# A change to a kernel

A Trainium2 kernel in raw Bass. Each change is traced through the code before it is run; then its result is given, and at the end why.

## The inputs

From the reference program:

~~~python
kernel_name = 'mk_decoder_postln_d1_seqx_r4_871be3'
~~~

The reference program's inputs, by name, type and shape:

~~~text
x: float32 [4, 1024, 256]
ctx_1024: float32 [4, 154, 256]
L0_attn_Wq: float32 [16, 256, 64]
L0_attn_Wk: float32 [16, 256, 64]
L0_attn_Wv: float32 [16, 256, 64]
L0_attn_Wp: float32 [1024, 256]
L0_attn_bp: float32 [256]
L0_xattn_conv_w: float32 [4, 256, 256]
L0_xattn_conv_b: float32 [256]
L0_ffn_Wg: float32 [256, 8]
L0_ffn_W1: float32 [8, 256, 1024]
L0_ffn_W2: float32 [8, 1024, 256]
~~~

## The kernel

This version passes the check below. Parts that the changes do not touch are left out, as marked.

~~~python
import concourse.bass as bass
from concourse import mybir
from contextlib import ExitStack
F32 = mybir.dt.float32
F32R = mybir.dt.float32r
ACT = mybir.ActivationFunctionType
ALU = mybir.AluOpType
AX = mybir.AxisListType
P = 128
BANK = 512
EARLY_BATCHES = 2
HILO = 2
QK_BITES = 4
V_BITES = 4
IT_BITES = 2 * QK_BITES + V_BITES
Q0, Q1, K0, K1 = range(QK_BITES)
BITE_SLOTS = ((1, 2, 3, 5), (1, 2, 3, 5, 6, 7, 9, 10))
def bites_to(pair, of_it):
    return IT_BITES * of_it + (QK_BITES if pair == 0 else IT_BITES)
def v_bites_to(of_it):
    return IT_BITES * of_it + QK_BITES + V_BITES
def wait(eng, sem, value):
    if isinstance(value, int) and value <= 0:
        return
    eng.wait_ge(sem, value)
def wait_then(eng, sem, value, passed):
    wait(eng, sem, value)
    if not isinstance(value, int):
        eng.sem_inc(passed, 1)
def build_constants(nc, ctx):
    ident = ctx.enter_context(nc.sbuf_tensor("ident", [P, P], F32))
    ident_zeroed = ctx.enter_context(nc.semaphore("ident_zeroed"))
    ident_ready = ctx.enter_context(nc.semaphore("ident_ready"))
    passed = ctx.enter_context(nc.semaphore("passed"))
    return ident, ident_zeroed, ident_ready, passed
def build_attention(nc, x, xT_parts, Wq, Wk, Wv, o_dram, const, xT, qk_hi, qk_lo, early):
    B, _, _, KC, N = xT_parts.shape
    H, D, E = Wq.shape
    TILES = N // P
    HP = TILES
    CH = BANK // P
    PAIR_T = 2 * TILES
    IT_T = 2 * PAIR_T
    ITS = B * H // 4
    PER_BATCH = H // 4
    NT = ITS * IT_T
    PAIRS = 2 * ITS
    SCALE = E ** -0.5
    CHUNKS = NT // CH
    T_PAIRS = TILES // 2
    GROUPS = B * T_PAIRS
    ASM = 12
    assert 2 * E == P and HP == 8 and SCALE == 0.125
    ident, ident_zeroed, ident_ready, _ = const
    FIRST_WORK = [("x^T", g) for g in range(T_PAIRS)] + [("bite", k) for k in range(QK_BITES)]
    rest = iter(range(T_PAIRS, GROUPS))
    FIRST_WORK += [("x^T", next(rest)) for _ in range(T_PAIRS)]
    for k in range(V_BITES):
        FIRST_WORK.append(("bite", QK_BITES + k))
        FIRST_WORK += [("x^T", next(rest)) for _ in range((GROUPS - 2 * T_PAIRS) // V_BITES)]
    with ExitStack() as ctx:
        def sb(name, shape, dt=F32):
            return ctx.enter_context(nc.sbuf_tensor(name, shape, dt))
        def sem(name):
            return ctx.enter_context(nc.semaphore(name))
        w_raw = sb("w_raw", [P, 2, KC, 2 * E])
        w_hi = sb("w_hi", [P, 2, KC, 2 * E], F32R)
        w_lo = sb("w_lo", [P, 2, KC, 2 * E], F32R)
        wv_raw = sb("wv_raw", [P, KC, 4 * E])
        wv_hi = sb("wv_hi", [P, KC, 4 * E], F32R)
        wv_lo = sb("wv_lo", [P, KC, 4 * E], F32R)
        q_st = sb("q_st", [P, 2, 2, N], F32R)
        k_hh = sb("k_hh", [P, 2, 2, N], F32R)
        k_ll = sb("k_ll", [P, 2, 2, N], F32R)
        v_st = sb("v_st", [P, 3, HP, 2, HILO, E], F32R)
        probs = sb("probs", [P, 2, N])
        pT_hi = sb("pT_hi", [P, 2, HP, BANK], F32R)
        pT_lo = sb("pT_lo", [P, 2, HP, BANK], F32R)
        oT = sb("oT", [P, 2, BANK])
        o_sum = sb("o_sum", [P, CH, E])
        o_out = sb("o_out", [P, 2, TILES, 2 * E])
        neg_max = sb("neg_max", [P, 4])
        row_sum = sb("row_sum", [P, IT_T])
        inv_sum = sb("inv_sum", [P, CH])
        scores = [ctx.enter_context(nc.psum_tensor(f"scores{i}", [P, N], F32)) for i in range(2)]
        pT_ps = [ctx.enter_context(nc.psum_tensor(f"pT_ps{i}", [P, CH, P], F32)) for i in range(2)]
        av_ps = ctx.enter_context(nc.psum_tensor("av_ps", [P, BANK], F32))
        misc_ps = ctx.enter_context(nc.psum_tensor("misc_ps", [P, BANK], F32))
        x_tok = [buf.rearrange("p (t d) -> p t d", d=D)
                 for buf in (probs[:, :, :].rearrange("p a n -> p (a n)"),
                             o_out[:, :, :, :].rearrange("p a t e -> p (a t e)"))]
        def xT_place(b):
            if b == 0:
                return xT[:, 0], xT[:, 1]
            if b == 3:
                return q_st[:, 1], k_hh[:, 1]
            both = (pT_lo[:, b - 1].rearrange("p m n -> p (m n)")
                    .rearrange("p (a k n) -> p a k n", a=HILO, k=KC))
            return both[:, 0], both[:, 1]
        FIRST_BANKS = (misc_ps, av_ps)
        xT_ps = [bank[:, 0:BANK].rearrange("p (k n) -> p k n", k=KC) for bank in scores]
        x_in = [sem(f"x_in{b}") for b in range(B)]
        x_half_in = sem("x_half_in")
        x_transposed = sem("x_transposed")
        xT_high_done = sem("xT_high_done")
# ... lines 106 to 114 left out
        xT_loaded = sem("xT_loaded")
        qk_laid = sem("qk_laid")
        scores_ready = sem("scores_ready")
        max_ready = sem("max_ready")
# ... lines 119 to 122 left out
        av_ready = sem("av_ready")
        oT_done = sem("oT_done")
        fold_ready = sem("fold_ready")
        fold_read = sem("fold_read")
        inv_done = sem("inv_done")
# ... lines 128 to 133 left out
        def run(eng, slot):
            for tt in range(IT_T):
                slot(0, tt)
            with eng.Fori(1, ITS - 1) as it:
                for tt in range(IT_T):
                    slot(it, tt)
            for tt in range(IT_T):
                slot(ITS - 1, tt)
            for tt in range(IT_T, IT_T + CH + 2):
                slot(ITS - 1, tt)
        def exists(it, tt, ahead=0):
            return not (isinstance(it, int) and it == ITS - 1 and tt + ahead >= IT_T)
        def bite_of(pair, u):
            return BITE_SLOTS[pair].index(u) if u in BITE_SLOTS[pair] else None
        def bites_before(it, pair, u):
            return bites_to(pair, it) + (V_BITES if pair == 0 else 0) + sum(x < u for x in BITE_SLOTS[pair])
        def v_view(bank):
            return bank[:, :].rearrange("p (m a h e) -> p a m h e", m=2, a=2, h=2)
        def v_part(k, part):
            mts = slice(2 * (k - QK_BITES), 2 * (k - QK_BITES) + 2)
            return v_st[:, 0:2, mts, :, part, :]
        @block.sync
        def _(sp):
            def load_w(g, head):
                wait_then(sp, w_split, g, const[3])
                for i, w in enumerate((Wq, Wk)):
                    for k in range(KC):
                        sp.dma_start(w_raw[:, i, k, :].rearrange("p (h e) -> p h e", h=2),
                                     w[bass.ds(head, 2), k * P:(k + 1) * P, :].rearrange("h d e -> d h e")
                                     ).then_inc(w_loaded, 16)
            def load_wv(it, head):
                wait_then(sp, wv_split, it, const[3])
                for k in range(KC):
                    sp.dma_start(wv_raw[:, k, :].rearrange("p (h e) -> p h e", h=4),
                                 Wv[bass.ds(head, 4), k * P:(k + 1) * P, :].rearrange("h d e -> d h e")
                                 ).then_inc(wv_loaded, 16)
            def move_v(it):
                wait_then(sp, bite_lo_done, v_bites_to(it), const[3])
                wait(sp, av_ready, 8 * it)
                sp.dma_start(v_st[:, 2].rearrange("p m h a e -> p (m h a e)").bitcast(F32),
                             v_st[:, 1].rearrange("p m h a e -> p (m h a e)").bitcast(F32)).then_inc(v_moved, 16)
            def load_xT(batch):
                sp.dma_start(xT[:, :, :, :].rearrange("p a k n -> p (a k n)").bitcast(F32),
                             xT_parts[bass.ds(batch, 1)].rearrange("b p a k n -> p (b a k n)")
                             ).then_inc(xT_loaded, 16)
            def lay_out(g, par, bites):
                wait_then(sp, bite_lo_done, bites, const[3])
                wait(sp, scores_ready, PAIR_T * (g - 1))
                lay_out_q(par)
                lay_out_k(par)
            lo, hi = slice(0, E), slice(E, P)
            def lay_out_q(par):
                for h in range(2):
                    rows = slice(h * E, (h + 1) * E)
                    for dst, src in ((q_st[lo, par, h], qk_hi[rows, 0]), (q_st[hi, par, h], qk_lo[rows, 0])):
                        sp.dma_start(dst.bitcast(F32), src.bitcast(F32)).then_inc(qk_laid, 16)
            def lay_out_k(par):
                for h in range(2):
                    rows = slice(h * E, (h + 1) * E)
                    for buf, src in ((k_hh, qk_hi[rows, 1]), (k_ll, qk_lo[rows, 1])):
                        for half in (lo, hi):
                            sp.dma_start(buf[half, par, h].bitcast(F32), src.bitcast(F32)).then_inc(qk_laid, 16)
            def store_o(g, par, batch, head):
                wait_then(sp, o_done, 4 * (g + 1), const[3])
                sp.dma_start(o_dram[bass.ds(batch, 1), :, bass.ds(head * E, 2 * E)]
                             .rearrange("b (t p) n -> p (b t) n", p=P), o_out[:, par]).then_inc(o_stored, 16)
            def step(it, s):
                g = 2 * it + s
                final = isinstance(it, int) and it == ITS - 1
                if not final:
                    nxt = it + 1
# ... lines 205 to 220 left out
            def store_xT(b):
                sp.wait_ge(xT_low_done, T_PAIRS * (b + 1))
                for part in range(HILO):
                    sp.dma_start(xT_parts[b, :, part], xT_place(b)[part].bitcast(F32)).then_inc(xT_stored[b], 16)
            def load_x(b):
                wait(sp, x_transposed, T_PAIRS * (b - 1))
                sp.dma_start(x_tok[b % 2], x[b].rearrange("(t p) d -> p t d", p=P)).then_inc(x_in[b], 16)
            half = TILES // 2
            x_rows = x[0].rearrange("(t p) d -> p t d", p=P)
            sp.dma_start(x_tok[0][:, 0:half], x_rows[:, 0:half]).then_inc(x_half_in, 16)
            load_w(0, 0)
            sp.dma_start(x_tok[0][:, half:], x_rows[:, half:]).then_inc(x_in[0], 16)
            load_wv(0, 0)
            load_x(1)
# ... lines 235 to 250 left out
            for s in range(2):
                step(ITS - 1, s)
            sp.wait_ge(qk_laid, 16 * ASM * PAIRS)
            early.load_wp(sp)
            sp.wait_ge(o_stored, 16 * (PAIRS - 1))
# ... lines 256 to 260 left out
        def _(pool):
            def split_w(g, read):
                wait(pool, w_loaded, 4 * 16 * (g + 1))
                wait_then(pool, bite_ready, read, const[3])
                pool.tensor_copy(w_hi[:, :, :, :], w_raw[:, :, :, :]).then_inc(w_split_hi, 1)
                wait(pool, w_split_hi, g + 1)
                pool.tensor_tensor(w_lo[:, :, :, :], w_raw[:, :, :, :], w_hi[:, :, :, :].bitcast(F32),
                                   ALU.subtract).then_inc(w_split, 1)
            def split_wv(it):
                wait(pool, wv_loaded, 2 * 16 * (it + 1))
                wait_then(pool, bite_ready, v_bites_to(it - 1), const[3])
                pool.tensor_copy(wv_hi[:, :, :], wv_raw[:, :, :]).then_inc(wv_split_hi, 1)
                wait(pool, wv_split_hi, it + 1)
                pool.tensor_tensor(wv_lo[:, :, :], wv_raw[:, :, :], wv_hi[:, :, :].bitcast(F32),
                                   ALU.subtract).then_inc(wv_split, 1)
            def step(it):
                split_w(2 * it + 2, bites_to(1, it))
                split_wv(it + 1)
                split_w(2 * it + 3, bites_to(0, it + 1))
            pool.memset(ident[:, :], 0.0).then_inc(ident_zeroed, 1)
            pool.wait_ge(ident_zeroed, 1)
            pool.affine_select(out=ident[:, :], in_=ident[:, :], compare_op=ALU.not_equal, fill=1.0,
                               base=0, pattern=[[-1, P]], channel_multiplier=1).then_inc(ident_ready, 1)
            split_w(0, 0)
# ... lines 285 to 291 left out
        def _(pe):
            def misc_free(folds, bites):
                wait(pe, fold_read, folds)
                wait(pe, bite_lo_done, bites)
            def bite(g, k, of_it, bank):
                if k < QK_BITES:
                    wait(pe, w_split, g + 1)
                    i, c = divmod(k, 2)
                    cols = slice(c * BANK, (c + 1) * BANK)
                    for n, (w, part) in enumerate(((w_hi, 0), (w_lo, 0), (w_hi, 1))):
                        for kc in range(KC):
                            last = pe.matmul(bank[:, :], w[:, i, kc, :], xT[:, part, kc, cols],
                                             start=(n == 0 and kc == 0), stop=(n == 2 and kc == KC - 1))
                else:
# ... lines 306 to 313 left out
                last.then_inc(bite_ready, 1)
            def score(it, tt):
                T = it * IT_T + tt
                pair, u = divmod(tt, PAIR_T)
                h, j = divmod(u, TILES)
                par = pair % 2
                if u == 0:
                    wait(pe, qk_laid, 16 * ASM * ((T // PAIR_T if isinstance(T, int) else 2 * it + pair) + 1))
                wait(pe, probs_ready, T - 1)
                q = q_st[:, par, h, j * P:(j + 1) * P]
                for c in range(N // BANK):
                    cols = slice(c * BANK, (c + 1) * BANK)
                    pe.matmul(scores[tt % 2][:, cols], q, k_hh[:, par, h, cols], start=True, stop=False)
                    last = pe.matmul(scores[tt % 2][:, cols], q, k_ll[:, par, h, cols], start=False, stop=True)
                last.then_inc(scores_ready, 1)
            def slot(it, tt):
                T = it * IT_T + tt
                pair, u = divmod(tt, PAIR_T)
                first = isinstance(it, int) and it == 0
                if exists(it, tt, 2):
                    score(it, tt + 2)
                if exists(it, tt):
                    wait(pe, probs_ready, T + 1)
                    for half in range(2):
                        wait(pe, pT_lo_done, 2 * T + half - 1)
                        for m in range(CH):
                            mt = half * CH + m
                            last = pe.transpose(pT_ps[half][:, m, :], probs[:, tt % 2, mt * P:(mt + 1) * P],
                                                ident[:, :])
                        last.then_inc(pT_ready, 1)
                if (not first or tt >= CH) and exists(it, tt, -CH):
                    c, part = it * (IT_T // CH) + tt // CH - 1, tt % CH
                    cpar, ch = (tt // CH - 1) % 2, (tt // CH - 1) % 8
                    vpar, h = divmod(ch // 2, 2)
                    if part == 0:
                        wait(pe, pT_lo_done, 2 * CH * (c + 1))
                        wait(pe, oT_done, c)
                        of_it, of_pair = divmod((tt // CH - 1) // 4, 2)
                        if of_pair == 0:
                            wait(pe, bite_lo_done, v_bites_to(it + of_it))
                        else:
                            wait(pe, v_moved, 16 * (it + of_it + 1))
                    for mt in (2 * part, 2 * part + 1):
                        v = v_st[:, 2 * vpar, mt, h].rearrange("p a e -> p (a e)")
                        pe.matmul(av_ps[:, :], v, pT_hi[:, cpar, mt, :], start=(mt == 0), stop=False)
                        last = pe.matmul(av_ps[:, :], v, pT_lo[:, cpar, mt, :], start=False, stop=(mt == HP - 1))
                    if part == CH - 1:
                        last.then_inc(av_ready, 1)
                folds = it * (IT_T // CH) + tt // CH - 1
                k = bite_of(pair, u) if pair < 2 else None
                if k is not None and exists(it, tt, PAIR_T):
                    wait(pe, xT_loaded, 16 * (it + pair))
                    misc_free(folds, bites_before(it, pair, u))
                    bite(2 * it + pair + 1, k, it + pair, misc_ps)
                if tt % CH == 0 and (not first or tt >= 2 * CH) and exists(it, tt, -2 * CH):
                    f = folds - 1
                    wait(pe, oT_done, f + 1)
                    if exists(it, tt, PAIR_T):
                        done = bites_before(it, pair, u)
                    else:
                        done = bites_to(1, it)
                    misc_free(f, done)
                    for m in range(CH):
                        last = pe.transpose(misc_ps[:, m * P:(m + 1) * P],
                                            oT[:, (tt // CH) % 2, m * P:(m + 1) * P], ident[:, :])
                    last.then_inc(fold_ready, 1)
            pe.wait_ge(ident_ready, 1)
            for kind, n in FIRST_WORK:
                if kind == "bite":
                    pe.wait_ge(xT_low_done, T_PAIRS)
                    wait(pe, bite_lo_done, n - 1)
                    bite(0, n, 0, FIRST_BANKS[n % 2])
                else:
                    b, i = divmod(n, T_PAIRS)
# ... lines 388 to 392 left out
                    for t in range(2):
                        for k in range(KC):
                            last = pe.transpose(xT_ps[n % 2][:, k, t * P:(t + 1) * P],
                                                x_tok[b % 2][:, 2 * i + t, k * P:(k + 1) * P], ident[:, :])
                    last.then_inc(x_transposed, 1)
            pe.wait_ge(xT_low_done, GROUPS)
# ... lines 399 to 402 left out
        def _(act):
            def bite_hi(g, k, of_it, before, bank):
                wait(act, bite_ready, before + 1)
                if k < QK_BITES:
                    i, c = divmod(k, 2)
                    wait(act, qk_laid, 16 * ASM * g)
                    act.activation(qk_hi[:, i, c * BANK:(c + 1) * BANK], bank[:, :], ACT.Copy,
                                   scale=SCALE if i == 0 else 1.0).then_inc(bite_hi_done, 1)
                else:
                    wait(act, av_ready, 8 * of_it - 4)
                    wait(act, v_moved, 16 * of_it)
                    act.activation(v_part(k, 0), v_view(bank), ACT.Copy).then_inc(bite_hi_done, 1)
            def exp(it, tt):
                T = it * IT_T + tt
                wait(act, max_ready, T + 1)
                wait(act, pT_ready, 2 * (T - 1))
                act.activation(probs[:, tt % 2, :], scores[tt % 2][:, :], ACT.Exp,
                               bias=neg_max[:, tt % 4:tt % 4 + 1],
                               accum_out=row_sum[:, tt % IT_T:tt % IT_T + 1]).then_inc(probs_ready, 1)
            def slot(it, tt):
                T = it * IT_T + tt
                pair, u = divmod(tt, PAIR_T)
                first = isinstance(it, int) and it == 0
                k = bite_of(pair, u - 1) if pair < 2 else None
                if k is not None and exists(it, tt, PAIR_T):
                    bite_hi(2 * it + pair + 1, k, it + pair, bites_before(it, pair, u - 1), misc_ps)
                if tt % CH == 0 and (not first or tt >= 2 * CH) and exists(it, tt, -2 * CH):
                    c = it * (IT_T // CH) + tt // CH - 2
                    wait(act, av_ready, c + 1)
                    wait(act, fold_ready, c - 1)
                    act.activation(oT[:, (tt // CH) % 2, :], av_ps[:, :], ACT.Copy).then_inc(oT_done, 1)
                if isinstance(it, int) and it == ITS - 1 and tt == IT_T - CH:
                    act.wait_ge(bite_ready, bites_to(1, it))
                    early.split_wp_high(act)
                if exists(it, tt, 1):
                    exp(it, tt + 1)
                if exists(it, tt):
                    c = it * (IT_T // CH) + tt // CH
                    if tt % CH == 0:
                        wait(act, av_ready, c - 1)
                    for half in range(2):
                        wait(act, pT_ready, 2 * T + half + 1)
                        act.activation(pT_hi[:, (tt // CH) % 2, half * CH:(half + 1) * CH,
                                             (tt % CH) * P:(tt % CH + 1) * P],
                                       pT_ps[half][:, :, :], ACT.Copy).then_inc(pT_hi_done, 1)
            for kind, n in FIRST_WORK:
                if kind == "bite":
                    bite_hi(0, n, 0, n, FIRST_BANKS[n % 2])
                else:
                    b, i = divmod(n, T_PAIRS)
                    act.wait_ge(x_transposed, n + 1)
                    act.activation(xT_place(b)[0][:, :, i * 2 * P:(i + 1) * 2 * P], xT_ps[n % 2], ACT.Copy
                                   ).then_inc(xT_high_done, 1)
            exp(0, 0)
            run(act, slot)
        @block.vector
        def _(dve):
            def bite_lo(k, before, bank):
                wait(dve, bite_hi_done, before + 1)
                if k < QK_BITES:
                    i, c = divmod(k, 2)
                    cols = slice(c * BANK, (c + 1) * BANK)
                    dve.scalar_tensor_tensor(out=qk_lo[:, i, cols], in0=bank[:, :],
                                             scalar=SCALE if i == 0 else 1.0, in1=qk_hi[:, i, cols].bitcast(F32),
                                             op0=ALU.mult, op1=ALU.subtract).then_inc(bite_lo_done, 1)
                else:
                    dve.tensor_tensor(v_part(k, 1), v_view(bank), v_part(k, 0).bitcast(F32), ALU.subtract
                                      ).then_inc(bite_lo_done, 1)
            def maximum(it, tt):
                T = it * IT_T + tt
                wait(dve, scores_ready, T + 1)
                dve.tensor_reduce(neg_max[:, tt % 4:tt % 4 + 1], scores[tt % 2][:, :], AX.X, ALU.max,
                                  negate=True).then_inc(max_ready, 1)
            def slot(it, tt):
                T = it * IT_T + tt
                pair, u = divmod(tt, PAIR_T)
                first = isinstance(it, int) and it == 0
                k = bite_of(pair, u - 1) if pair < 2 else None
                if k is not None and exists(it, tt, PAIR_T):
                    bite_lo(k, bites_before(it, pair, u - 1), misc_ps)
                if tt % CH == 1 and (not first or tt >= 2 * CH) and exists(it, tt, -2 * CH - 1):
                    ft = tt // CH - 2
                    f = it * (IT_T // CH) + ft
                    fpair, ch = divmod(ft % (IT_T // CH), 4)
                    h, half = divmod(ch, 2)
                    sums = (ft * CH) % IT_T
                    wait(dve, o_done, f)
                    dve.reciprocal(inv_sum[:, :], row_sum[:, sums:sums + CH]).then_inc(inv_done, 1)
                    wait(dve, fold_ready, f + 1)
                    dve.tensor_reduce(o_sum[:, :, :], misc_ps[:, :].rearrange("p (m a e) -> p m e a", m=CH, a=2),
                                      AX.X, ALU.add).then_inc(fold_read, 1)
                    wait(dve, inv_done, f + 1)
                    wait(dve, fold_read, f + 1)
                    if ch == 0:
                        wait(dve, o_stored, 16 * (2 * it + (ft // 4) - 1))
                    dve.tensor_tensor(o_out[:, fpair, half * CH:(half + 1) * CH, h * E:(h + 1) * E],
                                      o_sum[:, :, :], inv_sum[:, :].rearrange("p (m a) -> p m a", a=1)
                                      .broadcast_to([P, CH, E]), ALU.mult).then_inc(o_done, 1)
                if exists(it, tt, 2):
                    maximum(it, tt + 2)
                if exists(it, tt):
                    if first and tt in (0, CH):
                        dve.wait_ge(xT_stored[1 + tt // CH], 16 * HILO)
                    for half in range(2):
                        wait(dve, pT_hi_done, 2 * T + half + 1)
                        where = (slice(None), (tt // CH) % 2, slice(half * CH, (half + 1) * CH),
                                 slice((tt % CH) * P, (tt % CH + 1) * P))
                        dve.tensor_tensor(pT_lo[where], pT_ps[half][:, :, :], pT_hi[where].bitcast(F32),
                                          ALU.subtract).then_inc(pT_lo_done, 1)
            for kind, n in FIRST_WORK:
                if kind == "bite":
                    bite_lo(n, n, FIRST_BANKS[n % 2])
                else:
# ... lines 516 to 518 left out
                    dve.tensor_tensor(xT_place(b)[1][:, :, cols], xT_ps[n % 2],
                                      xT_place(b)[0][:, :, cols].bitcast(F32), ALU.subtract).then_inc(xT_low_done, 1)
            maximum(0, 0)
            maximum(0, 1)
            run(dve, slot)
class ForProjection:
    RING = 3
    TILES = 2
    def __init__(self, nc, ctx, xT, qk_hi, qk_lo, o_dram, Wp):
        HE, D = Wp.shape
        CC = HE // P
# ... lines 530 to 536 left out
        self.wp_in = ctx.enter_context(nc.semaphore("wp_in"))
        self.wp_hi_done = ctx.enter_context(nc.semaphore("wp_hi_done"))
        self.wp_split = ctx.enter_context(nc.semaphore("wp_split"))
        self.o_in = [ctx.enter_context(nc.semaphore(f"o_in{i}")) for i in range(self.RING)]
    def load_wp(self, sp):
        for h in range(2):
            sp.dma_start(self.wp_raw[h * (P // 2):(h + 1) * (P // 2), :, :], self.wp_rows[h]).then_inc(self.wp_in, 16)
    def load_o(self, sp, s):
        sp.dma_start(self.o_tok[s % self.RING], self.o_rows[s * P:(s + 1) * P, :]).then_inc(self.o_in[s % self.RING], 16)
    def split_wp_high(self, act):
        act.wait_ge(self.wp_in, 32)
        act.activation(self.wp_hi, self.wp_raw, ACT.Copy).then_inc(self.wp_hi_done, 1)
    def split_wp_low(self, pool):
        pool.wait_ge(self.wp_hi_done, 1)
        pool.tensor_tensor(self.wp_lo, self.wp_raw, self.wp_hi.bitcast(F32), ALU.subtract).then_inc(self.wp_split, 1)
class ExpertWeights:
    PIECES = 4
    def __init__(self, nc, ctx, W1, W2):
        _, D, HID = W1.shape
        self.W1, self.W2 = W1, W2
        shapes = ([P, D // P, HID], [P, HID // P, D])
        self.raw = [ctx.enter_context(nc.sbuf_tensor(f"w{i + 1}_raw", s, F32)) for i, s in enumerate(shapes)]
        self.high = [ctx.enter_context(nc.sbuf_tensor(f"w{i + 1}_hi", s, F32R)) for i, s in enumerate(shapes)]
        self.low = [ctx.enter_context(nc.sbuf_tensor(f"w{i + 1}_lo", s, F32R)) for i, s in enumerate(shapes)]
        self.loaded = [ctx.enter_context(nc.semaphore(f"w{i + 1}_in")) for i in range(2)]
        self.high_done = [ctx.enter_context(nc.semaphore(f"w{i + 1}_hi_done")) for i in range(2)]
        self.split = [ctx.enter_context(nc.semaphore(f"w{i + 1}_split")) for i in range(2)]
    def load(self, sp, i, e):
        W = (self.W1, self.W2)[i]
        sp.dma_start(self.raw[i][:, :, :], W[e].rearrange("(k p) n -> p k n", p=P)).then_inc(self.loaded[i], 16)
    def piece(self, w, j):
        flat = w[:, :, :].rearrange("p a b -> p (a b)")
        size = flat.shape[1] // self.PIECES
        return flat[:, j * size:(j + 1) * size]
    def split_high(self, act, i, e, j):
        act.wait_ge(self.loaded[i], 16 * (e + 1))
        act.activation(self.piece(self.high[i], j), self.piece(self.raw[i], j), ACT.Copy
                       ).then_inc(self.high_done[i], 1)
    def split_low(self, pool, i, e):
        for j in range(self.PIECES):
            pool.wait_ge(self.high_done[i], self.PIECES * e + j + 1)
            pool.tensor_tensor(self.piece(self.low[i], j), self.piece(self.raw[i], j),
                               self.piece(self.high[i], j).bitcast(F32), ALU.subtract).then_inc(self.split[i], 1)
    def wait_split(self, eng, i, e):
        eng.wait_ge(self.split[i], self.PIECES * (e + 1))
def build_project_route(nc, o_dram, x, bp, ctx_in, conv_w, conv_b, Wg, x2, send_to, xe_dram, late_sent, early,
                        weights, const):
    B, N, D = x.shape
    HE = o_dram.shape[2]
    CC = HE // P
    S = ctx_in.shape[1]
    RATE = conv_w.shape[0]
    TILES = B * N // P
    TB = N // P
    HALF = N // 2
    TC = (S - RATE) // RATE + 1
    KC = D // P
    EX = Wg.shape[1]
    CAP = N // EX
    HT = HALF // P
    CT, CP = divmod(HALF - TC, P)
    MT, MP = divmod(N - S, P)
    SC = S - P * (TB - 1 - MT)
    SM = S % P
    RING = early.RING
    LAG = 2
    STEADY = dict(move=3, old=3, comp=5, stats=5, norm=6,
                  x2T=7, logits=8, gates=11, counts=12, places=13)
    NEXT_TO_LAST = dict(move=3, old=3, comp=5, stats=5, norm=6,
                        x2T=7, logits=8, gates=12, counts=12, places=15)
    LAST = dict(old=2, comp=3, move=3, stats=5, norm=6,
                x2T=6, logits=6, gates=7, counts=7, places=8)
    SLOTS = TILES + LAST["places"] + 1
    SCHEDULE = [STEADY] * (B - 2) + [NEXT_TO_LAST, LAST]
    GROUP = {b: 2 for b in range(B - 1)}
    GROUP[B - 1] = 4
    assert CT == HT - 1 and MT == TB - 2 and CP + TC == P and SC + MP == P and S == P + SM and MP + SM == P
    ident, _, _, _ = const
    ID, GATE = D, D + 1
    with ExitStack() as ctx:
        def sb(name, shape, dt=F32):
            return ctx.enter_context(nc.sbuf_tensor(name, shape, dt))
        def psum(name, shape):
            return ctx.enter_context(nc.psum_tensor(name, shape, F32))
        def sem(name):
            return ctx.enter_context(nc.semaphore(name))
# ... lines 623 to 643 left out
        before = sb("before", [P, P])
        ones = sb("ones", [P, P])
        rank = sb("rank", [P, EX])
        lower = sb("lower", [P, EX, EX])
# ... lines 648 to 669 left out
        row = sb("row", [P, TB])
# ... lines 671 to 674 left out
        def old_ps(b):
            bank = oT_ps[0][:, 0:4] if b == B - 1 else wide_ps[:, :, :, :].rearrange("p a k n -> p (a k) n")
            return bank.rearrange("p a n -> p (a n)").rearrange("p (k n) -> p k n", k=KC)
        def comp_ps(b):
            bank = oT_ps[0][:, 4:6] if b == B - 1 else wide_ps[:, 0]
            return bank.rearrange("p k n -> p (k n)")
        def x2T_ps(b, i):
            if b == B - 1:
                return oT_ps[1 - i][:, :, :].rearrange("p (a k) n -> p a k n", k=KC)
            return wide_ps[:, :, :, :]
        def x2T_sb(b, i):
            first = GROUP[b] * i if b == B - 1 else 0
            return x2T[:, first:first + GROUP[b], :, :]
        def logits_ps(b):
            bank = y_ps[0] if b == B - 1 else thin_ps
            return bank[:, 0:TB * EX].rearrange("p (t e) -> p t e", t=TB)
        def total_ps(b):
            bank = y_ps[0] if b == B - 1 else thin_ps
            return bank[:, TB * EX:(TB + 1) * EX]
# ... lines 694 to 737 left out
        MOVES = 4
        NEW = 3
        CONSTS = 8
        def stages(s):
            found = []
            for b in range(B):
                for name, k in SCHEDULE[b].items():
                    groups = TB // GROUP[b] if name in ("x2T", "logits", "norm") else 1
                    i = s - TB * (b + 1) - k
                    if b == B - 1:
                        found += [(b, name, i) for i in range(groups) if s == TB * (b + 1) + k]
                    elif 0 <= i < groups:
                        found.append((b, name, i))
            return found
        def groups_before(b, i):
            return sum(TB // GROUP[c] for c in range(b)) + i
        @block.sync
        def _(sp):
            def load_o(s):
                wait(sp, oT_ready, s - RING + 1)
                sp.dma_start(o_tok[s % RING], early.o_rows[s * P:(s + 1) * P, :]).then_inc(o_in[s % RING], 16)
            def load_x(b):
                sp.dma_start(x1_b[:, b], x[b].rearrange("(t p) d -> p t d", p=P)).then_inc(x_in[b], 16)
            def load_new(b):
                sp.dma_start(x2_b[CP:P, b, CT, :], conv_b.rearrange("(a n) -> a n", a=1).broadcast_to([TC, D])
                             ).then_inc(new_in[b], 16)
                sp.dma_start(x2_b[MP:P, b, MT, :], ctx_in[b, 0:SC, :]).then_inc(new_in[b], 16)
                sp.dma_start(x2_b[:, b, TB - 1, :], ctx_in[b, SC:S, :]).then_inc(new_in[b], 16)
# ... lines 766 to 792 left out
        def _(pool):
# ... lines 794 to 797 left out
            def add_bias(b):
                pool.wait_ge(x_in[b], 16)
                pool.tensor_tensor(x1_b[:, b], x1_b[:, b], bias, ALU.add).then_inc(xb_done, 1)
            for b in range(2):
                add_bias(b)
                if b == 0:
                    pool.memset(old_T[:, :, :, :], 0.0).then_inc(old_cleared, 1)
                    pool.iota(rank[:, :], pattern=[[-1, EX]], base=EX, channel_multiplier=0,
                              allow_small_or_imprecise_dtypes=True).then_inc(consts_set, 1)
                    pool.iota(base[:, :, :], pattern=[[CAP, B], [B * CAP, EX]], base=0, channel_multiplier=0,
                              allow_small_or_imprecise_dtypes=True).then_inc(consts_set, 1)
                    pool.iota(x2[:, :, ID:ID + 1].bitcast(mybir.dt.uint32), pattern=[[P, TILES]], base=0,
                              channel_multiplier=1).then_inc(consts_set, 1)
# ... lines 811 to 838 left out
        def _(pe):
# ... lines 840 to 869 left out
            def products(b, name, i):
# ... lines 871 to 881 left out
                if name == "counts":
# ... lines 883 to 886 left out
                    pe.matmul(total_ps(b), ones[:, :], tiles_before[:, TB, :], start=True,
                              stop=True).then_inc(count_ready, 1)
            for s in range(SLOTS):
                if s < TILES:
# ... lines 891 to 917 left out
        def _(act):
            act.wait_ge(consts_set, 1)
            def stage(b, name, i):
# ... lines 921 to 928 left out
                if name == "x2T":
                    n = groups_before(b, i)
                    act.wait_ge(x2T_ready, n + 1)
                    wait(act, logits_ready, groups_before(b, 0) if b == B - 1 else n)
                    act.activation(x2T_sb(b, i), x2T_ps(b, i), ACT.Copy).then_inc(x2T_done, 1)
                if name == "gates":
                    act.wait_ge(shifted, b + 1)
                    act.activation(gates[:, :, :], logits[:, :, :], ACT.Exp).then_inc(exp_done, 1)
            for s in range(SLOTS):
                if s < TILES:
                    act.wait_ge(oT_ready, s + 1)
                    wait(act, y_ready, s - LAG)
                    act.activation(oT_hi[:, s % (LAG + 1)], oT_ps[s % 2][:, :, :], ACT.Copy).then_inc(oT_hi_done, 1)
                for b_name_i in stages(s):
                    stage(*b_name_i)
# ... lines 944 to 953 left out
                if 0 <= tile < TILES:
                    par = tile % 2
                    act.wait_ge(shift_done, tile + 1)
                    act.activation(x1[:, tile, :], x1[:, tile, :], ACT.Identity, scale=scale[:, par:par + 1],
                                   bias=shift[:, par:par + 1]).then_inc(x1_done, 1)
        @block.vector
        def _(dve):
            steps = [0]
            def step(ins):
                steps[0] += 1
                ins.then_inc(dve_step, 1)
                dve.wait_ge(dve_step, steps[0])
            def spread(a):
                return a[:, :].rearrange("p (t a) -> p t a", a=1).broadcast_to([P, TB, EX])
            def over_tokens(a):
                return a[:, :].rearrange("p (a e) -> p a e", a=1).broadcast_to([P, TB, EX])
            def place_old(b):
                dve.wait_ge(old_ready, b + 1)
                dve.wait_ge(old_cleared, 1)
                wait(dve, comp_ready, b)
                for kc in range(KC):
                    last = dve.tensor_copy(old_T[:, :, kc, CP:P],
                                           old_ps(b)[:, kc, 0:TC * RATE].rearrange("p (t r) -> p r t", r=RATE))
                last.then_inc(old_placed, 1)
# ... lines 978 to 1000 left out
            def norm(b):
                dve.wait_ge(root2_done, b + 1)
                step(dve.reciprocal(scale2[:, :], root2[:, :]))
                if b < B - 1:
                    dve.scalar_tensor_tensor(out=shift2[:, :], in0=moments2[:, :, 0], scalar=-1.0,
                                             in1=scale2[:, :], op0=ALU.mult, op1=ALU.mult).then_inc(shift2_done, 1)
                    return
                for t in range(TB):
                    dve.tensor_scalar(x2_b[:, b, t, :], x2_b[:, b, t, :], moments2[:, t, 0:1],
                                      scale2[:, t:t + 1], ALU.subtract, ALU.mult).then_inc(x2_done, 1)
# ... lines 1011 to 1066 left out
            for s in range(SLOTS):
# ... lines 1068 to 1076 left out
                if 0 <= before_it < TILES:
                    par = before_it % 2
                    dve.wait_ge(root_done, before_it + 1)
                    wait(dve, x1_done, before_it - 1)
                    dve.reciprocal(scale[:, par:par + 1], root[:, par:par + 1]).then_inc(scale_done, 1)
                for b, name, i in reversed(stages(s)):
                    if name in steps_of and i == 0:
# ... lines 1084 to 1094 left out
                if 0 <= tile < TILES:
                    par = tile % 2
                    dve.wait_ge(z_done, tile + 1)
                    dve.bn_stats(stats[:, par, :], x1[:, tile, :]).then_inc(stats_done, 1)
                    dve.wait_ge(stats_done, tile + 1)
                    wait(dve, shift_done, tile - 1)
                    dve.bn_aggr(moments[:, par, :], stats[:, par, :]).then_inc(moments_done, 1)
def build_experts(nc, weights, x2, send_to, xe_dram, late_sent, out, const):
    EX, D, HID = weights.W1.shape
    B, N, _ = out.shape
    KC = D // P
    HC = HID // P
    ROWL = xe_dram.shape[1]
    ID, GATE = D, D + 1
    R = B * N // EX
    RT = R // P
    TB = N // P
    PASSES = [(0, 0, EARLY_BATCHES), (0, EARLY_BATCHES, RT)] + [(e, 0, RT) for e in range(1, EX)]
    assert RT == B
    XE_RING = 3
    assert R == BANK
    ident = const[0]
    with ExitStack() as ctx:
        def sb(name, shape, dt=F32):
            return ctx.enter_context(nc.sbuf_tensor(name, shape, dt))
        def sem(name):
            return ctx.enter_context(nc.semaphore(name))
        def split_pair(name, shape):
            return sb(name + "_hi", shape, F32R), sb(name + "_lo", shape, F32R)
# ... lines 1124 to 1134 left out
        xeT_ps = ctx.enter_context(nc.psum_tensor("xeT_ps", [P, KC, R], F32))
        h_ps = [ctx.enter_context(nc.psum_tensor(f"h_ps{i}", [P, R], F32)) for i in range(2)]
        y_ps = [ctx.enter_context(nc.psum_tensor(f"y_ps{i}", [P, D], F32)) for i in range(RT)]
# ... lines 1138 to 1156 left out
        def wait_sent(eng, e):
            if e >= 0:
                eng.wait_ge(sent[e % 2], 16 * RT * (e // 2 + 1))
        out_rows = out.rearrange("b n d -> (b n) d")
        LAST = HC - 1
# ... lines 1162 to 1164 left out
            def load_xe(e, tiles, done):
                wait_sent(sp, e - XE_RING)
                rows = xe_dram[e * R + tiles[0] * P:e * R + tiles[1] * P, :]
                sp.dma_start(xe[:, e % XE_RING, tiles[0]:tiles[1]], rows.rearrange("(t p) d -> p t d", p=P)
                             ).then_inc(done, 16)
# ... lines 1170 to 1182 left out
            def split_w1(e):
                pool.wait_ge(h_ready, HC * (e + 1))
                weights.split_low(pool, 0, e)
            def split_w2(e):
                wait(pool, y_ready, RT * e)
                weights.split_low(pool, 1, e)
            def send(e):
                for t in range(RT):
                    pool.wait_ge(out_done, RT * e + t + 1)
                    token = xe[:, e % XE_RING, t, ID:ID + 1].bitcast(mybir.dt.uint32)
                    pool.indirect_dma_start(out=out_rows, out_offset=bass.IndirectOffsetOnAxis(ap=token, axis=0),
                                            in_=y[:, e % 2, t, :], in_offset=None).then_inc(sent[e % 2], 16)
# ... lines 1195 to 1210 left out
            def transpose_rows(p):
                e, t0, t1 = PASSES[p]
                if p == 0:
                    pe.wait_ge(xe_first_in, 16)
                else:
                    pe.wait_ge(xe_in[e % XE_RING], 16 * (e // XE_RING + 1))
                wait(pe, xeT_done, p)
                for k in range(KC):
                    for t in range(t0, t1):
                        last = pe.transpose(xeT_ps[:, k, t * P:(t + 1) * P], xe[:, e % XE_RING, t, k * P:(k + 1) * P],
                                            ident[:, :])
                last.then_inc(xeT_ready, 1)
# ... lines 1223 to 1251 left out
        def _(act):
            def split_w1(e):
                act.wait_ge(h_ready, HC * (e + 1))
                for j in range(weights.PIECES):
                    weights.split_high(act, 0, e, j)
            def split_w2(e, j):
                wait(act, y_ready, RT * e)
                weights.split_high(act, 1, e, j)
            def rows_high(p):
                e, t0, t1 = PASSES[p]
                rows = slice(t0 * P, t1 * P)
                act.wait_ge(xeT_ready, p + 1)
                if e > 0:
                    act.wait_ge(h_ready, HC * p)
                act.activation(xeT[0][:, :, rows], xeT_ps[:, :, rows], ACT.Copy).then_inc(xeT_hi_done, 1)
            def take_root(e):
                act.wait_ge(eps_set, 1)
                act.wait_ge(moments_done, RT * (e + 1))
                wait(act, scale_done, e - 1)
                act.activation(root[:, e % 2, :], moments[:, e % 2, :, 1], ACT.Sqrt, bias=eps[:, :]
                               ).then_inc(root_done, 1)
# ... lines 1273 to 1293 left out
        def _(dve):
            dve.memset(eps[:, :], 1e-5).then_inc(eps_set, 1)
            def rows_low(p):
                rows = slice(PASSES[p][1] * P, PASSES[p][2] * P)
                dve.wait_ge(xeT_hi_done, p + 1)
                dve.tensor_tensor(xeT[1][:, :, rows], xeT_ps[:, :, rows], xeT[0][:, :, rows].bitcast(F32),
                                  ALU.subtract).then_inc(xeT_done, 1)
            def add_rows(e):
                for t in range(RT):
# ... lines 1303 to 1305 left out
                    dve.scalar_tensor_tensor(out=y[:, e % 2, t, :], in0=y_ps[t][:, :], scalar=rows[:, GATE:GATE + 1],
                                             in1=rows[:, 0:D], op0=ALU.mult, op1=ALU.add).then_inc(z_done, 1)
                for t in range(RT):
                    dve.wait_ge(z_done, RT * e + t + 1)
# ... lines 1310 to 1314 left out
            def norm(e):
                dve.wait_ge(root_done, e + 1)
                dve.reciprocal(scale[:, e % 2, :], root[:, e % 2, :]).then_inc(scale_done, 1)
                dve.wait_ge(scale_done, e + 1)
                for t in range(RT):
                    dve.tensor_scalar(y[:, e % 2, t, :], y[:, e % 2, t, :], moments[:, e % 2, t, 0:1],
                                      scale[:, e % 2, t:t + 1], ALU.subtract, ALU.mult).then_inc(out_done, 1)
            rows_low(0)
            for p, (e, t0, t1) in enumerate(PASSES):
                rows = slice(t0 * P, t1 * P)
                wait(dve, y_ready, RT * e)
                for c in range(HC):
                    n = p * HC + c
                    dve.wait_ge(gelu_done, n + 1)
                    dve.tensor_copy(h[0][:, c, rows], h_act[:, n % 2, rows]).then_inc(h_hi_done, 1)
                    dve.wait_ge(h_hi_done, n + 1)
                    dve.tensor_tensor(h[1][:, c, rows], h_act[:, n % 2, rows], h[0][:, c, rows].bitcast(F32),
# ... lines 1332 to 1340 left out
def build(nc, x, ctx_in, Wq, Wk, Wv, Wp, bp, conv_w, conv_b, Wg, W1, W2, out):
    B, N, D = x.shape
    H, _, E = Wq.shape
    HID = W1.shape[2]
    TILES = B * N // P
    ROWL = D + 4
    xT_parts = nc.dram_tensor("xT_parts", [B, P, HILO, D // P, N], F32, kind="Internal").ap()
    o_dram = nc.dram_tensor("o_tokens", [B, N, H * E], F32, kind="Internal").ap()
    xe_dram = nc.dram_tensor("expert_rows", [B * N, ROWL], F32, kind="Internal").ap()
    with ExitStack() as ctx:
        const = build_constants(nc, ctx)
        xT = ctx.enter_context(nc.sbuf_tensor("xT", [P, HILO, D // P, N], F32R))
        qk_hi = ctx.enter_context(nc.sbuf_tensor("qk_hi", [P, 2, N], F32R))
        qk_lo = ctx.enter_context(nc.sbuf_tensor("qk_lo", [P, 2, N], F32R))
# ... lines 1355 to 1357 left out
        x2 = ctx.enter_context(nc.sbuf_tensor("x2", [P, TILES, ROWL], F32))
        send_to = ctx.enter_context(nc.sbuf_tensor("send_to", [P, TILES], mybir.dt.uint32))
        late_sent = ctx.enter_context(nc.semaphore("late_sent"))
# ... lines 1361 to 1363 left out
_INS = ['x', 'ctx_1024', 'L0_attn_Wq', 'L0_attn_Wk', 'L0_attn_Wv', 'L0_attn_Wp', 'L0_attn_bp',
        'L0_xattn_conv_w', 'L0_xattn_conv_b', 'L0_ffn_Wg', 'L0_ffn_W1', 'L0_ffn_W2']
def kernel(**inputs):
# ... lines 1367 to 1372 left out
    for name in _INS:
        a = _np.ascontiguousarray(inputs[name])
        arrays[f"in_{name}_dram"] = a
        args.append(nc.dram_tensor(f"in_{name}_dram", a.shape, _mybir.dt.from_np(a.dtype), kind="ExternalInput").ap())
    shape = inputs['x'].shape
    args.append(nc.dram_tensor("out_dram", shape, _mybir.dt.float32, kind="ExternalOutput").ap())
# ... lines 1379 to 1382 left out
~~~

## The check

Each version is built for the chip and then run in the instruction-level simulator with its race detector on. The run must end, and the outputs must be finite and agree with the reference within bounds. A version can fail by a data race, a semaphore race, a deadlock, NaN or inf, wrong values, a read of memory that it has not written, or a refusal by the build. The simulator fills memory that was never written with NaN and refuses most reads of bytes that still belong to an earlier tile.

## Change 1, to the kernel above

~~~diff
--- before.py
+++ after.py
@@ -49,7 +49,7 @@
     CHUNKS = NT // CH
     T_PAIRS = TILES // 2
     GROUPS = B * T_PAIRS
-    ASM = 12
+    ASM = 16
     assert 2 * E == P and HP == 8 and SCALE == 0.125
     ident, ident_zeroed, ident_ready, _ = const
     FIRST_WORK = [("x^T", g) for g in range(T_PAIRS)] + [("bite", k) for k in range(QK_BITES)]
@@ -70,13 +70,14 @@
         wv_hi = sb("wv_hi", [P, KC, 4 * E], F32R)
         wv_lo = sb("wv_lo", [P, KC, 4 * E], F32R)
         q_st = sb("q_st", [P, 2, 2, N], F32R)
-        k_hh = sb("k_hh", [P, 2, 2, N], F32R)
-        k_ll = sb("k_ll", [P, 2, 2, N], F32R)
+        q_sw = sb("q_sw", [P, 2, 2, N], F32R)
+        k_hh = sb("k_hh", [P, 2, 2, BANK], F32R)
+        k_ll = sb("k_ll", [P, 2, 2, BANK], F32R)
         v_st = sb("v_st", [P, 3, HP, 2, HILO, E], F32R)
         probs = sb("probs", [P, 2, N])
         pT_hi = sb("pT_hi", [P, 2, HP, BANK], F32R)
         pT_lo = sb("pT_lo", [P, 2, HP, BANK], F32R)
-        oT = sb("oT", [P, 2, BANK])
+        oT = sb("oT", [P, BANK])
         o_sum = sb("o_sum", [P, CH, E])
         o_out = sb("o_out", [P, 2, TILES, 2 * E])
         neg_max = sb("neg_max", [P, 4])
@@ -93,7 +94,7 @@
             if b == 0:
                 return xT[:, 0], xT[:, 1]
             if b == 3:
-                return q_st[:, 1], k_hh[:, 1]
+                return q_st[:, 1], q_sw[:, 1]
             both = (pT_lo[:, b - 1].rearrange("p m n -> p (m n)")
                     .rearrange("p (a k n) -> p a k n", a=HILO, k=KC))
             return both[:, 0], both[:, 1]
@@ -185,14 +186,17 @@
             def lay_out_q(par):
                 for h in range(2):
                     rows = slice(h * E, (h + 1) * E)
-                    for dst, src in ((q_st[lo, par, h], qk_hi[rows, 0]), (q_st[hi, par, h], qk_lo[rows, 0])):
+                    for dst, src in ((q_st[lo, par, h], qk_hi[rows, 0]), (q_st[hi, par, h], qk_lo[rows, 0]),
+                                     (q_sw[lo, par, h], qk_lo[rows, 0]), (q_sw[hi, par, h], qk_hi[rows, 0])):
                         sp.dma_start(dst.bitcast(F32), src.bitcast(F32)).then_inc(qk_laid, 16)
             def lay_out_k(par):
                 for h in range(2):
                     rows = slice(h * E, (h + 1) * E)
-                    for buf, src in ((k_hh, qk_hi[rows, 1]), (k_ll, qk_lo[rows, 1])):
-                        for half in (lo, hi):
-                            sp.dma_start(buf[half, par, h].bitcast(F32), src.bitcast(F32)).then_inc(qk_laid, 16)
+                    for half, cols in ((lo, slice(0, BANK)), (hi, slice(BANK, N))):
+                        sp.dma_start(k_hh[half, par, h].bitcast(F32), qk_hi[rows, 1, cols].bitcast(F32)
+                                     ).then_inc(qk_laid, 16)
+                        sp.dma_start(k_ll[half, par, h].bitcast(F32), qk_lo[rows, 1, cols].bitcast(F32)
+                                     ).then_inc(qk_laid, 16)
             def store_o(g, par, batch, head):
                 wait_then(sp, o_done, 4 * (g + 1), const[3])
                 sp.dma_start(o_dram[bass.ds(batch, 1), :, bass.ds(head * E, 2 * E)]
@@ -320,11 +324,16 @@
                 if u == 0:
                     wait(pe, qk_laid, 16 * ASM * ((T // PAIR_T if isinstance(T, int) else 2 * it + pair) + 1))
                 wait(pe, probs_ready, T - 1)
-                q = q_st[:, par, h, j * P:(j + 1) * P]
-                for c in range(N // BANK):
-                    cols = slice(c * BANK, (c + 1) * BANK)
-                    pe.matmul(scores[tt % 2][:, cols], q, k_hh[:, par, h, cols], start=True, stop=False)
-                    last = pe.matmul(scores[tt % 2][:, cols], q, k_ll[:, par, h, cols], start=False, stop=True)
+                rows = slice(j * P, (j + 1) * P)
+                lower, upper = slice(0, E), slice(E, P)
+                c0, c1 = slice(0, BANK), slice(BANK, N)
+                out = scores[tt % 2]
+                pe.matmul(out[:, c0], q_st[lower, par, h, rows], k_hh[lower, par, h, :], start=True, stop=False)
+                pe.matmul(out[:, c1], q_sw[upper, par, h, rows], k_hh[upper, par, h, :], start=True, stop=False)
+                pe.matmul(out[:, c0], q_st[lower, par, h, rows], k_ll[lower, par, h, :], start=False, stop=False)
+                pe.matmul(out[:, c1], q_sw[upper, par, h, rows], k_ll[upper, par, h, :], start=False, stop=False)
+                pe.matmul(out[:, c0], q_sw[lower, par, h, rows], k_hh[lower, par, h, :], start=False, stop=True)
+                last = pe.matmul(out[:, c1], q_st[upper, par, h, rows], k_hh[upper, par, h, :], start=False, stop=True)
                 last.then_inc(scores_ready, 1)
             def slot(it, tt):
                 T = it * IT_T + tt
@@ -375,7 +384,7 @@
                     misc_free(f, done)
                     for m in range(CH):
                         last = pe.transpose(misc_ps[:, m * P:(m + 1) * P],
-                                            oT[:, (tt // CH) % 2, m * P:(m + 1) * P], ident[:, :])
+                                            oT[:, m * P:(m + 1) * P], ident[:, :])
                     last.then_inc(fold_ready, 1)
             pe.wait_ge(ident_ready, 1)
             for kind, n in FIRST_WORK:
@@ -429,8 +438,8 @@
                 if tt % CH == 0 and (not first or tt >= 2 * CH) and exists(it, tt, -2 * CH):
                     c = it * (IT_T // CH) + tt // CH - 2
                     wait(act, av_ready, c + 1)
-                    wait(act, fold_ready, c - 1)
-                    act.activation(oT[:, (tt // CH) % 2, :], av_ps[:, :], ACT.Copy).then_inc(oT_done, 1)
+                    wait(act, fold_ready, c)
+                    act.activation(oT[:, :], av_ps[:, :], ACT.Copy).then_inc(oT_done, 1)
                 if isinstance(it, int) and it == ITS - 1 and tt == IT_T - CH:
                     act.wait_ge(bite_ready, bites_to(1, it))
                     early.split_wp_high(act)
~~~

### Trace

1. Inventory of the diff, in order.
 - `ASM` goes from 12 to 16. It scales every `qk_laid` target: PE score, ACT `bite_hi`, and the final SP wait.
 - New SBUF buffer `q_sw` [P,2,2,N]. `k_hh` and `k_ll` shrink to [P,2,2,BANK], and `oT` to [P,BANK].
 - `xT_place(3)` returns `q_sw[:, 1]` in place of `k_hh[:, 1]`.
 - `lay_out_q` gains two DMAs per head, into `q_sw`. `lay_out_k` moves column halves onto partition halves.
 - `score` issues six 64-row matmuls instead of four 128-row ones, into both banks of `scores[tt % 2]`.
 - The fold transposes read the single `oT`.
 - ACT's `oT` copy waits `fold_ready` at `c` instead of `c - 1`.

2. Does 16 match the increments? `lay_out_q` has 2 heads times 4 pairs, so 8 DMAs. `lay_out_k` has 2 heads times 2 halves times 2 DMAs, so 8. Together 16 DMAs of 16 give 256 per pair, and `16 * ASM` is 256. For g=0, PE at T=0 waits 256; for the next pair, 512. Could a later pair's DMAs fill an earlier pair's count? Pair g's first QK bite on ACT waits `qk_laid, 16 * ASM * g`, so layouts 0 to g-1 have finished before `qk_hi` is rewritten, and `lay_out(g)` waits those bites through `bite_lo_done`. Two layouts are therefore never both in flight, and the count is unambiguous. The end wait, `16 * ASM * PAIRS`, equals the sum.

3. Space: `q_sw` adds 2*2*1024*4 = 16,384 bytes per partition. `k_hh` and `k_ll` each drop from 16,384 to 8,192, which removes 16,384. `oT` drops 2,048. The total falls by 2 KiB.

4. Layout shapes. `k_hh[half, par, h]` is [64, 512]; the source `qk_hi[rows, 1, cols]` is [64, 512] for both column slices. `q_sw[lo, par, h]` is [64, 1024], from `qk_lo[rows, 0]`, also [64, 1024]. For h=1, `rows` is 64 to 128 while `lo` is 0 to 64: a DMA may move between partitions, as the earlier q copies did. Each partition step is in dim 0.

5. Contents of the score product. For columns 0 to 511, `q_st[lower]` is q high, `k_hh[lower]` is k high of those columns, and `k_ll[lower]` is k low. The terms are high*high, high*low, and `q_sw[lower]` (q low) * k high. For columns 512 to 1023, `q_sw[upper]` is q high, times `k_hh[upper]` and `k_ll[upper]`, which hold the second half of the columns; then `q_st[upper]`, which is q low, times k high. Both banks receive the same three terms. The low*low term, present in the old 128-row product, is gone. It is the product of two split residues, and the V-free bites already work with only three terms (`(w_hi, 0), (w_lo, 0), (w_hi, 1)`), so a visible deviation is not expected.

6. Accumulation flags: `c0` is the first 2 KiB bank of `scores`, `c1` the second. Each gets one `start=True` at its first matmul, then two without. The Trainium skill says a first matmul clears bits only in the bank it writes, so interleaving the two groups is harmless: neither start touches the other's bank.

7. Row tiles: can a matmul on rows 0–63 and one on rows 64–127 meet in a bank? The lower ones write only `c0`, the upper only `c1`. The Trainium skill's page on PSUM makes two row tiles of one tiling mode writing one bank × quadrant the collision; here the banks differ throughout. Each operand pair starts at the same partition, 0 or 64, legal row positions, and output begins at partition 0 with 128 columns. In the slots, the neighbours on PE, the transposes into `pT_ps` and the matmuls into `av_ps` or `misc_ps`, use other banks.

8. `scores_ready` rides on the last upper matmul only. Is the lower tile's last write covered? The Trainium skill on TensorE states that matmuls complete in program order, even across concurrent tiles, and that a single increment on the last one is sound. Consequently `maximum` and `exp` see both banks complete. Reuse of a scores bank still goes through `wait(pe, probs_ready, T - 1)`, unchanged: at T=2 it requires exp 0, which reads all of `scores[0]`.

9. Overwrite of `q_sw` and the smaller k buffers: `lay_out` waits `scores_ready, PAIR_T * (g - 1)` before any of its DMAs. For g=2 it needs 16 scores, that is all of pair 0, the last user of parity 0. `q_sw` goes through the same wait as `q_st`, since `lay_out_q` issues both.

10. Batch 3 staging: `q_sw[:, 1]` is [P,2,N], the same [P,KC,N] form as the old `k_hh[:, 1]`, with KC=2 from the 2,048-element slice. DVE writes it in first work, using `xT_place(b)[1]`; `store_xT(3)` reads it after `xT_low_done`. Could the first parity-1 layout overwrite it before the store has read it? The old k layout had the same need for `k_hh[:, 1]`, and `q_st[:, 1]` for the high part. `lay_out` runs q and k back to back, with no wait between, so if the whole call is preceded by the store's wait, `q_sw` is covered as well. That wait is in the omitted lines of `step` and the SP start; it is not printed. First pair DMAs use parity 0, which the staging does not touch. The unseen wait cannot be charged as a fault.

11. `oT` as one buffer. ACT copy c runs in the slot with tt = 4(c+2), PE fold c in the same slot number. Copy c must follow fold c-1's reads; folds 0 to c-1 give `fold_ready` = c, precisely the new wait. c=0 (tt=8): skipped, nothing was read. c=1 (tt=12): needs fold 0, issued by PE at tt=8. In the loop at tt=0, c = 8*it-2, which needs fold 8*it-3, issued at tt=28 of the previous trip. Last: tt=36 of the tail, same four-slot distance.

12. Does the stronger wait close a cycle? Fold c-1 on PE at tt-4 needs `oT_done` c, given by ACT at tt-4; `fold_read` c-1, from DVE near tt-7; and `bite_lo_done` for bites before that u, whose ACT and DVE halves stand in earlier slots or earlier in the same slot. PE's AV group at tt-4 needs `oT_done` of a copy that ACT makes at tt-4, ahead of its next one. None of these waits on ACT's copy at tt. PE's fold c at tt waits `oT_done` c+1, after the copy. The order is acyclic.

13. DVE reads `misc_ps`, not `oT`; no other printed line indexes `oT` with two entries in attention, and the sole `k_hh` and `k_ll` readers are in `score`. The name `lower` inside `score` is local.

14. Weighing: counts, shapes, banks and the `oT` handshake close. The riskiest new access is the `oT` overwrite, closed by `wait(act, fold_ready, c)`; next the parity-1 `q_sw` staging, guarded together with `q_st` by a wait among the omitted lines. The forecast is a pass.

Verdict before the run: it passes the check (chance of passing: 87 in 100).

### Result

The version passed the check. It also gave the right result on a Trainium2 chip.

## Why change 1 passed

A near version failed with a data race:

~~~text
PsumBankConflict: PSUM bank conflict (core 0): PE WRITE(scores0) and the earlier PE WRITE(scores0) both use PSUM bank 1, partitions 0-31, and nothing orders them: the earlier instruction is PE instruction #140 and engine PE is only synchronized with PE instructions through #136. PSUM collision: two Tensor Engine matmuls from different row tiles (stationary operands at SBUF partitions 64 and 0, tiling mode 64x128) write the same PSUM bank quadrant (partitions 0-127 and 0-127) without ordering. The PE array runs different row tiles of one tiling mode concurrently; on trn2 this is NRT error 1004 (PSUM_COLLISION) at 4 or more fp32 columns per matmul and silently wrong sums at 1-2 columns.
[cut]
~~~

From that version to this one (the hunks that bear on the fault; 3 others are left out):

~~~diff
--- before.py
+++ after.py
@@ -328,10 +329,10 @@
                 c0, c1 = slice(0, BANK), slice(BANK, N)
                 out = scores[tt % 2]
-                pe.matmul(out[:, c0], q_st[lower, par, h, rows], k_hh[lower, par, h, c0], start=True, stop=False)
-                pe.matmul(out[:, c1], q_sw[upper, par, h, rows], k_hh[upper, par, h, c1], start=True, stop=False)
+                pe.matmul(out[:, c0], q_st[lower, par, h, rows], k_hh[lower, par, h, :], start=True, stop=False)
+                pe.matmul(out[:, c1], q_sw[upper, par, h, rows], k_hh[upper, par, h, :], start=True, stop=False)
                 pe.matmul(out[:, c0], q_st[lower, par, h, rows], k_ll[lower, par, h, :], start=False, stop=False)
                 pe.matmul(out[:, c1], q_sw[upper, par, h, rows], k_ll[upper, par, h, :], start=False, stop=False)
-                pe.matmul(out[:, c1], q_sw[lower, par, h, rows], k_hh[lower, par, h, c1], start=False, stop=True)
-                last = pe.matmul(out[:, c0], q_st[upper, par, h, rows], k_hh[upper, par, h, c0], start=False, stop=True)
+                pe.matmul(out[:, c0], q_sw[lower, par, h, rows], k_hh[lower, par, h, :], start=False, stop=True)
+                last = pe.matmul(out[:, c1], q_st[upper, par, h, rows], k_hh[upper, par, h, :], start=False, stop=True)
                 last.then_inc(scores_ready, 1)
             def slot(it, tt):
~~~

The place most likely to break is the score product. It is now cut into 64-row matmuls at stationary partitions 0 and 64, and the PE array may run these row tiles concurrently. The Trainium skill's PSUM page states the deciding rule: different row tiles may not access the same bank at the same time, and a TensorE write from each, in one tiling mode and without ordering, into one bank × quadrant is a collision. Program order of matmuls does not lift it.

Here all three `lower` matmuls write `out[:, c0]` and all three `upper` ones write `out[:, c1]`. The last two lines keep this: `pe.matmul(out[:, c0], q_sw[lower...` and `last = pe.matmul(out[:, c1], q_st[upper...`. Columns 0–511 of k lie in the lower partitions and 512–1023 in the upper, so each row tile has the data its own bank needs.

The near version swapped these two: `q_sw[lower...]` went to `c1` and `q_st[upper...]` to `c0`. Its message reports `scores0`, bank 1, with stationary operands at partitions 64 and 0. The pair is not named by code line; likely it is an earlier `q_sw[upper...]` write to `c1` or its `k_ll` successor, against the `q_sw[lower...]` write to `c1`. The message gives error 1004 on trn2 for this. The near version on a chip: not run.

The single `oT` holds through `wait(act, fold_ready, c)`.

The trace in hindsight. The forecast was right. Step 7 decided it: "The lower ones write only `c0`, the upper only `c1`" is the very property whose loss the near version shows. Step 14 ranks the `oT` overwrite as the riskiest access, while the near version failed at the row tiles of step 7. The recounts agree: 16 DMAs give 256 per pair, SBUF falls by 2,048 bytes per partition, and copy c at tt = 4(c+2) needs fold c-1, issued four slots earlier.

Step 10 rested on left-out lines: the wait between `store_xT(3)` and the first parity-1 layout is not printed, and its location was assumed. The passing run settles that doubt for the simulator, and also the dropped low*low term of step 5, which stayed within the bounds. The chip run gave the right result as well.

To carry over. When a matmul is split into row tiles at different stationary partitions, list for each tile every PSUM bank it writes, and check that no two row tiles of one tiling mode share a bank × quadrant without ordering; issue order on TensorE does not count.
